# A change to a kernel

A Trainium2 kernel in raw Bass. Each change is traced through the code before it is run; then its result is given, and at the end why.

## The inputs

The reference program's inputs, by name, type and shape:

~~~text
x: float32 [6250, 256]
src: int32 [200000]
dst: int32 [200000]
edge_type_8: int32 [200000]
edge_weight1: float32 [200000, 1]
L0_gnn_weight: float32 [8, 256, 256]
L0_gnn_bias: float32 [256]
L1_gnn_Wq: float32 [256, 256]
L1_gnn_Wk: float32 [256, 256]
L1_gnn_Wv: float32 [256, 256]
L1_gnn_Wp: float32 [256, 256]
L1_gnn_bp: float32 [256]
L1_gnn_ln1_g: float32 [256]
L1_gnn_ln1_b: float32 [256]
L1_gnn_ln2_g: float32 [256]
L1_gnn_ln2_b: float32 [256]
L1_gnn_W1: float32 [256, 1024]
L1_gnn_b1: float32 [1024]
L1_gnn_W2: float32 [1024, 256]
L1_gnn_b2: float32 [256]
~~~

## The kernel

This version passes the check below. Parts that the changes do not touch are left out, as marked.

~~~python
from contextlib import ExitStack
import numpy as np
import concourse.bass as bass
from concourse import mybir
F32 = mybir.dt.float32
BF16 = mybir.dt.bfloat16
I32 = mybir.dt.int32
I16 = mybir.dt.int16
ALU = mybir.AluOpType
ACT = mybir.ActivationFunctionType
AX = mybir.AxisListType
P = 128
N, D, E = 6250, 256, 200000
REL, HEADS = 8, 8
HD = D // HEADS
# ... lines 16 to 35 left out
QUAD = 4
PAIR_T = T // 2
PAIRS = PAIR_T + W - 1
WALK = 2 * PAIRS
QUADS = WALK // QUAD
WALK_G = WALK // P
assert T % 2 == 0 and WALK % QUAD == 0 and WALK % P == 0
AW = D + HEADS
CH = P // HEADS
CHUNKS = WALK // CH
CHQ = CH // QUAD
ROW_RING = 3 * CHQ
ROW = 2 * D + HEADS
LAG_B = 2 * CHQ
# ... lines 50 to 56 left out
SCALE = 1.0 / float(np.sqrt(HD))
class Count:
    def __init__(self, sem):
        self.sem = sem
    def done(self, e, i):
        e.wait_ge(self.sem, i + 1)
    def free(self, e, i, ring):
        if i >= ring:
            e.wait_ge(self.sem, i - ring + 1)
class Chain:
    def __init__(self, e, sem):
        self.e, self.sem, self.n = e, sem, 0
    def __call__(self, ins):
        self.upto(self.add(ins))
    def add(self, ins):
        ins.then_inc(self.sem, 1)
        self.n += 1
        return self.n
# ... lines 75 to 77 left out
def staggered(chain, items, *steps):
    items = list(items)
    done = [[] for _ in steps]
    for n in range(len(items) + len(steps) - 1):
        for k, step in enumerate(steps):
            if 0 <= n - k < len(items):
                if k:
                    chain.upto(done[k - 1][n - k])
                ins = step(items[n - k])
                done[k].append(chain.add(ins) if ins is not None else 0)
    chain.upto(chain.n)
def build(nc, a, out):
    ctx = ExitStack()
    with ctx:
        def sb(name, cols, dt=F32, rows=P):
            return ctx.enter_context(nc.sbuf_tensor(name, [rows, cols], dt))
        def sem(name):
            return ctx.enter_context(nc.semaphore(name))
# ... lines 96 to 105 left out
        node_a = sb("node_a", (W + 1) * AW)
        EDGE_S = 12928
        big = sb("big", W * D + EDGE_S)
        node_b, edge_s = big[:, 0:W * D], big[:, W * D:]
        walk_s = sb("walk_s", 4 * WALK)
# ... lines 111 to 114 left out
        table = sb("table", (BLOCKS - 1) * BT + CC, I32)
        iota_q = sb("iota_q", 512)
        iota_p, neg_p, one_p = sb("iota_p", 1), sb("neg_p", 1), sb("one_p", 1)
        ident = sb("ident", P)
        early = sb("early", P + 512 + 256 + 480)
        ident_b = sb("ident_b", P, BF16)
        STATS = 3
        stats = sb("stats", STATS * 6)
        mv = sb("mv", W * 2)
        mv2 = sb("mv2", 2 * W * 2)
        rstd, nmr = sb("rstd", W), sb("nmr", W)
        pb = ctx.enter_context(nc.psum_tensor("pb", [P, 8, 512], F32))
        class Cut:
            def __init__(self, region):
                self.region, self.at = region, 0
            def __call__(self, cols, dt=F32):
                words = cols if dt in (F32, I32) else -(-cols // 2)
                piece = self.region[:, self.at:self.at + words]
                self.at += words
                assert self.at <= self.region.shape[1]
                return piece if dt == F32 else piece.bitcast(dt)[:, 0:cols]
        cut = Cut(early)
        tri, ones, iota_s = cut(P), cut(512), cut(512, I16)
        bias0 = cut(D)
        cut = Cut(node_a)
# ... lines 140 to 143 left out
        acc = node_a
        acc_w = node_a[:].rearrange("p (w d) -> p w d", w=W + 1)
        acc_q = node_a[:, AW:]
        cut = Cut(edge_s)
# ... lines 148 to 156 left out
        cut = Cut(node_b)
# ... lines 158 to 174 left out
        SUM_ROWS, SUM_HOTS, SORT_HOTS = 4, 5, 8
        sum_rows = node_b[:, 0:SUM_ROWS * 4 * D].rearrange("p (s k n) -> p s k n", s=SUM_ROWS, k=4)
        cut = Cut(walk_s)
# ... lines 178 to 187 left out
        cut = Cut(node_a)
        DIGITS = (P, W)
        sort_rec = cut(T * REC).rearrange("p (j f) -> p j f", f=REC)
        sort_pos, sort_mask, sort_cum, sort_dig = (cut(T) for _ in range(4))
        cut = Cut(walk_s)
        sort_idx = cut(T, I32)
        sort_tot, sort_offs, sort_end = cut(P), cut(P), cut(P)
        unsorted = sb("unsorted", 1, I32)
        cut = Cut(edge_s)
        wqkv = cut(KC * 3 * D).rearrange("p (k n) -> p k n", k=KC)
        x1t = cut(2 * D).rearrange("p (s k n) -> p s k n", s=2, k=KC)
        kv_out = cut(2 * 2 * D).rearrange("p (s n) -> p s n", s=2)
        cut = Cut(node_b)
        recs = cut(WALK_G * P * REC).rearrange("p (g e f) -> p g e f", g=WALK_G, e=P)
        pen_out = cut(WALK_G * PENS, BF16).rearrange("p (g n) -> p g n", g=WALK_G)
        cut = Cut(edge_s)
        UG = -(-PAIR_T // P)
        pair_row, w_row, w_tmp, dst_i = cut(WALK), cut(WALK), cut(WALK), cut(WALK)
        u_row = cut(UG * P)
        pair_col, odd_col, u_col, t_col = cut(WALK_G), cut(WALK_G), cut(UG), cut(WALK_G)
        u_item, odd_i = cut(UG), cut(WALK_G, I32)
        u_int, t_int = cut(UG, I32), cut(WALK_G, I32)
        ends_out = cut(WALK_G * 2).rearrange("p (g f) -> p g f", f=2)
        ends_pad = cut(2)
        ends_in = cut(SPAN * 2).rearrange("p (k f) -> p k f", f=2)
        cont, whole = cut(SPAN), cut(SPAN)
        carry_out = cut(4 * SPAN)
        rows = big[:, 0:ROW_RING * QUAD * ROW].rearrange("p (s k n) -> p s k n", s=ROW_RING, k=QUAD)
        cut = Cut(big[:, ROW_RING * QUAD * ROW:])
# ... lines 217 to 222 stand in the diff
        factor = cut(HEADS)
        off_e = sb("off_e", QUAD * P, BF16)
# ... lines 225 to 231 stand in the diff
        lead_hot, lead_off = sb("lead_hot", LEADS), sb("lead_off", LEADS)
        sel_h, sel_c = sb("sel_h", HEADS), sb("sel_c", 2 * SPAN)[:].rearrange("p (s c) -> p s c", s=2)
        sel_t = sb("sel_t", P, rows=HEADS)
        cut = Cut(edge_s)
        wp = cut(KC * D).rearrange("p (k n) -> p k n", k=KC)
        w1 = cut(KC * FFN).rearrange("p (k n) -> p k n", k=KC)
        w2 = cut(FC * D).rearrange("p (k n) -> p k n", k=FC)
        vec = {n: cut(D) for n in ("bp", "ln1_g", "ln1_b", "ln2_g", "ln2_b", "b2")}
        b1c = cut(FC)
        att_t = cut(2 * D).rearrange("p (s k n) -> p s k n", s=2, k=KC)
        h1_t = cut(2 * KC * 512).rearrange("p (s k n) -> p s k n", s=2, k=KC)
        hid = [r.rearrange("p (k n) -> p k n", k=FC) for r in (cut(FC * 512), walk_s[:, 0:FC * 512])]
        CHUNK = 8
        recip = sb("recip", CHUNK * HEADS)
        roots_s = sb("roots_s", 2 * 3 * CHUNK)
        class Windows:
            def __init__(self, e, name, n):
                self.e, self.n, self.regs = e, n, [e.alloc_register(f"{name}{k}") for k in range(2 * n)]
            def load(self, q):
                r = self.regs[q % 2 * self.n:(q % 2 + 1) * self.n]
                self.e.reg_load(r, table[0:1, q * self.n:(q + 1) * self.n])
                return [self.e.snap(x, min_val=0, max_val=(W - 1) * AW) for x in r]
        s_meet = sem("s_meet")
        meets = {}
        def meet(e):
            k = meets[e] = meets.get(e, 0) + 1
            e.drain().then_inc(s_meet, 1)
            e.wait_ge(s_meet, 5 * k)
        engines = {n: [] for n in ("sync", "gpsimd", "scalar", "tensor", "vector")}
# ... lines 261 to 290 left out
        def turn_x(e, w):
# ... lines 292 to 294 left out
            for k in range(KC):
                ins = e.transpose(pb[:, 5, k * P:(k + 1) * P], x_in[:, x_slot(w), k * P:(k + 1) * P], ident[:])
# ... lines 297 to 319 left out
        def store_xt(e, n):
            w, half = divmod(n, 2)
# ... lines 322 to 324 left out
        def load_whole(e, to, d, landed):
            whole = d.shape[0] // P // P
            e.dma_start(to.rearrange("p (g e) -> p g e", e=P)[:, 0:whole, :],
                        d[0:whole * P * P].rearrange("(g p e) -> p g e", p=P, e=P)).then_inc(landed, 16)
        def load_rest(e, to, d, landed):
            v = to.rearrange("p (g e) -> p g e", e=P)
# ... lines 331 to 356 left out
        def make_consts(e):
# ... lines 358 to 360 left out
            c(e.memset(ident[:], 0.0))
            c(e.affine_select(out=ident[:], in_=ident[:], compare_op=ALU.not_equal, fill=1.0, base=0,
# ... lines 363 to 371 left out
            c(e.tensor_copy(ident_b[:], ident[:]))
# ... lines 373 to 380 left out
        def edges_float(e):
# ... lines 382 to 403 left out
            for src, sh, ms, to, one in ((c_c, None, P - 1, loc_c, 1),
                                         (pos_c, 8, None, hi_c, 0), (pos_c, None, 255, lo_c, 0)):
                c(e.tensor_copy(int_c, src))
                if sh is not None:
# ... lines 408 to 410 left out
                c(e.tensor_scalar(to, int_c, float(one), None, ALU.add))
        PACK_BANKS = (0, 1, 6, 7)
        def edges_turn(e):
# ... lines 414 to 421 left out
            for n, (v, g0) in enumerate(packs):
                if n >= 4:
                    e.wait_ge(s_cols, n - 3)
                for g in range(g0, min(g0 + 4, RAW_G)):
                    ins = e.transpose(pb[:, PACK_BANKS[n % 4], (g - g0) * P:(g - g0 + 1) * P],
                                      turned[v][1].rearrange("p (g e) -> p g e", e=P)[:, g, :], ident[:])
# ... lines 428 to 437 left out
        def edges_cols(e):
# ... lines 439 to 446 left out
            e.dma_start(bias0, a["L0_gnn_bias"].rearrange("(a d) -> a d", a=1).to_broadcast([P, D]))\
# ... lines 448 to 452 left out
            for n, (v, g0) in enumerate(packs):
                e.wait_ge(s_turned, n + 1)
                cols = min(T - g0 * P, 512)
                to = turned[v][2]
                e.activation(to[:, g0 * P:g0 * P + cols], pb[:, PACK_BANKS[n % 4], 0:cols], ACT.Copy)\
# ... lines 458 to 474 left out
        def order_io(e):
            for n, (src, _) in enumerate(passes):
# ... lines 477 to 480 left out
        def order_rank(e):
            c = Chain(e, s_sv)
            for n, digits in enumerate(DIGITS):
# ... lines 484 to 497 left out
                c(e.tensor_tensor(sort_offs[:, 0:digits], sort_end[:, 0:digits], pb[:, 1, 0:digits], ALU.subtract))
# ... lines 499 to 501 left out
                for d in range(digits):
                    c(e.tensor_scalar(sort_mask, sort_dig, float(d), None, ALU.is_equal))
                    c(e.tensor_tensor_scan(sort_cum, ones[:, 0:1].to_broadcast([P, T]), sort_mask,
# ... lines 505 to 508 left out
        def order_count(e):
            for n, digits in enumerate(DIGITS):
# ... lines 511 to 514 left out
        def order_move(e):
            for n, (_, to) in enumerate(passes):
                e.wait_ge(s_ranked, n + 1)
                for j in range(T):
                    e.indirect_dma_start(to.rearrange("t (e f) -> (t e) f", f=REC),
                                         bass.IndirectOffsetOnAxis(ap=sort_idx[:, j:j + 1], axis=0),
# ... lines 521 to 528 left out
        built, weighed, moved, kept, perms, placed, got, carried, parted = (Count(sem("s_" + n)) for n in (
            "built", "weighed", "moved", "kept", "perms", "placed", "got", "carried", "parted"))
        hot, summed, added = (Count(sem(n)) for n in ("s_hot", "s_summed", "s_added"))
# ... lines 532 to 540 left out
        def sealing(t, lag):
            b, r = divmod(t - lag, BT)
# ... lines 543 to 557 left out
        def l0_gather(e):
# ... lines 559 to 562 left out
            for i in range(ITEMS):
                q, k = divmod(i, 4)
# ... lines 565 to 567 left out
                e.indirect_dma_start(sum_rows[:, q % SUM_ROWS, k, :], None, xt_table,
                                     bass.IndirectOffsetOnAxis(ap=idx_all[:, i:i + 1], axis=0))\
                    .then_inc(s_rows[q % SUM_ROWS], 16)
        def l0_scalar(e):
            def weigh(t):
                built.done(e, t)
                moved.free(e, t, SORT_HOTS)
                for v, byte in enumerate((lo_c, hi_c, loc_c)):
                    ins = e.activation(hot_v[:, t % SORT_HOTS, v, :], hot_q[:, t % SORT_HOTS, :], ACT.Copy,
                                       scale=byte[:, t:t + 1])
# ... lines 578 to 587 left out
            def slot(t):
# ... lines 589 to 591 left out
                if b is not None:
                    keep(b)
                b = sealing(t, 20)
                if b is not None and b < BLOCKS - 1:
# ... lines 596 to 610 left out
        def l0_tensor(e):
# ... lines 612 to 620 left out
            def turn_pos(b):
                n = tiles_of(b)
                e.wait_ge(s_pos, b + 1)
                e.transpose(ps_pos[:, 0:n], pos_r[0:n, b % 2, :], ident[0:n, 0:n]).then_inc(s_post, 1)
            def sort(t):
                b, u = divmod(t, BT)
# ... lines 627 to 631 left out
                vals = hot_v[:, t % SORT_HOTS, :, :].rearrange("p v q -> p (v q)")
                e.matmul(pb[:, 0, 0:3 * P], hot_c[:, t % SORT_HOTS, 0:P], vals, start=(u == 0), stop=last,
                         skip_group_check=True)
                ins = e.matmul(pb[0:COLS - P, 1, 0:3 * P], hot_c[:, t % SORT_HOTS, P:COLS], vals, start=(u == 0),
                               stop=last, skip_group_check=True)
                ins.then_inc(moved.sem, 1)
            def place(b):
# ... lines 639 to 645 left out
                for to, terms in ((ps_idx, ((lo, 0), (hi, 1))), (ps_loc, ((loc, 0),))):
                    for n, (v, m) in enumerate(terms):
                        e.matmul(to, kept_b[:, 0, v], perm_b[:, m, 0, :], start=(n == 0), stop=False,
                                 skip_group_check=True)
                        e.matmul(to, kept_b[0:R, 1, v], perm_b[0:R, m, 1, :], start=False, stop=False,
                                 skip_group_check=True)
                        ins = e.matmul(to, before[:, v], part_perm[:, m, :], start=False, stop=(n == len(terms) - 1),
                                       skip_group_check=True)
# ... lines 654 to 660 left out
            def slot(t):
# ... lines 662 to 664 left out
                if b is not None:
                    place(b)
                b = sealing(t, 18)
                if b is not None and b < BLOCKS - 1:
# ... lines 669 to 694 left out
            def total(i):
                q, k = divmod(i, 4)
# ... lines 697 to 699 left out
                added.free(e, i, SUM_BANKS)
# ... lines 701 to 707 left out
        def l0_vector(e):
            win = Windows(e, "l0_win", QUAD)
            here = e.alloc_register("l0_base")
            c = Chain(e, s_rank)
            at = {}
# ... lines 713 to 728 left out
            def offsets(b):
# ... lines 730 to 737 left out
                c(e.tensor_tensor(new_w, pages, pages0, ALU.subtract))
                c(e.tensor_tensor_scan(end, ones[:, 0:W], new_w, 0.0, ALU.add, ALU.add))
                c.add(e.scalar_tensor_tensor(part_w, pages0, -float(P), then, ALU.mult, ALU.add))
                c(e.tensor_tensor(start_w, end, new_w, ALU.subtract))
# ... lines 742 to 749 left out
                c.add(e.tensor_tensor(diag_w[0:W, 0, :], ident[0:W, 0:W], new_w[0:W, :], ALU.mult))
                c(e.tensor_tensor(diag_w[0:W, 1, :], ident[0:W, 0:W], start_w[0:W, :], ALU.mult))
# ... lines 752 to 756 left out
                c.add(e.tensor_tensor(dest[:, b, :], dest[:, b, :], col_win, ALU.subtract))
# ... lines 758 to 785 left out
            def finish(b):
# ... lines 787 to 795 left out
                c.add(e.tensor_scalar(table[0:1, bass.ds(base_of(b), CC)], ps_wrow, float(W - 1), float(AW),
# ... lines 797 to 814 left out
            def hots(t):
                k = t % SORT_HOTS
                moved.free(e, t, SORT_HOTS)
# ... lines 818 to 820 left out
            def permute(b):
# ... lines 822 to 831 left out
                e.tensor_scalar(stay_b, ident[0:W, 0:W], stay[0:W, b:b + 1], None, ALU.mult).then_inc(perms.sem, 1)
            def collect(b):
                placed.done(e, b)
                at_b = base_of(b)
                e.tensor_copy(idx_all[:, bass.ds(at_b, CC)], ps_idx)
                e.tensor_copy(loc_all[:, bass.ds(at_b, CC)], ps_loc).then_inc(got.sem, 1)
            def slot(t):
# ... lines 839 to 841 left out
                if b is not None:
                    permute(b)
                b = sealing(t, 14)
                if b is not None:
                    collect(b)
                rank_part(t)
            def add(i):
                if i % QUAD == 0:
                    for k, w in enumerate(win.load(i // QUAD)):
                        at[i + k] = w
                summed.done(e, i)
                added.free(e, i, 1)
                to = acc[:, bass.ds(at[i], D)]
                e.tensor_tensor(to, to, pb[:, SUM_AT + i % SUM_BANKS, 0:D], ALU.add).then_inc(added.sem, 1)
# ... lines 856 to 873 left out
            for i in range(ITEMS):
                got.done(e, block_of(i))
                summed.free(e, i, SUM_HOTS)
# ... lines 877 to 895 left out
        def mid_io(e):
            e.wait_ge(s_xpad, 1)
            for k, ws in enumerate(chunks):
# ... lines 899 to 904 left out
            for n, name in enumerate(("L1_gnn_Wq", "L1_gnn_Wk", "L1_gnn_Wv")):
# ... lines 906 to 915 left out
        def mid_vector(e):
            c = Chain(e, s_n1)
            e.memset(x1[:, W - 1, :], 0.0).then_inc(s_xpad, 1)
            c(e.memset(acc_w[:, :, D:AW], 0.0))
# ... lines 920 to 942 left out
        def mid_tensor(e):
            def turn(w):
# ... lines 945 to 947 left out
                for k in range(KC):
                    ins = e.transpose(pb[:, w % 2, k * P:(k + 1) * P], x1[:, w, k * P:(k + 1) * P], ident[:])
                ins.then_inc(s_nt, 1)
            e.wait_ge(s_wq, 48)
            turn(0)
            for w in range(W):
                if w + 1 < W:
                    turn(w + 1)
# ... lines 956 to 992 left out
        def walk_io(e):
# ... lines 994 to 996 left out
            e.dma_start(u_col[:, 0:g].unsqueeze(2), last[0:g * P, :].rearrange("(g p) n -> p g n", p=P),
# ... lines 998 to 1014 left out
        def walk_gather(e):
# ... lines 1016 to 1022 left out
            for g in range(WALK_G):
                e.indirect_dma_start(recs[:, g, :, :].rearrange("p e f -> p (e f)"), None, edge_table,
                                     bass.IndirectOffsetOnAxis(ap=t_int[:, g:g + 1], axis=0))\
                    .then_inc(s_recin, 16)
        def walk_vector(e):
# ... lines 1028 to 1051 left out
            c(e.tensor_reduce(sel_h[:], ident[:].rearrange("p (c h) -> p h c", h=HEADS), AX.X, ALU.add))
            c(e.tensor_reduce(sel_c[:, 0, 0:CH], ident[:].rearrange("p (c h) -> p c h", h=HEADS), AX.X, ALU.add))
            c(e.tensor_copy(sel_c[:, 1, 0:CH], sel_c[:, 0, 0:CH][:, ::-1]))
            c(e.tensor_copy(sel_t[:].rearrange("p (c h) -> p c h", h=HEADS),
                            ident[0:HEADS, 0:HEADS].unsqueeze(1).to_broadcast([HEADS, CH, HEADS])))
# ... lines 1057 to 1059 left out
            for b in range(0, WALK, 512):
                n = min(WALK - b, 512)
                c(e.tensor_tensor(w_row[:, b:b + n], pair_row[:, b:b + n], pb[:, b // 512, 0:n], ALU.subtract))
            w_pair = w_row.rearrange("p (i k) -> p i k", k=2)[:, :, 0]
            c(e.tensor_scalar(table[0:1, 0:PAIRS], w_pair[0:1, :], float(AW), None, ALU.mult))
# ... lines 1065 to 1081 left out
            c(e.tensor_scalar(pen_out[:, :, 1:P], flag[:, :, 1:P], 1.0, -LOW, ALU.subtract, ALU.mult))
            for k in range(2):
                c(e.tensor_tensor(flag, node, ends_out[:, :, k:k + 1].to_broadcast([P, WALK_G, P]), ALU.is_equal))
                c(e.tensor_scalar(pen_out[:, :, P + 2 + k * P:P + 2 + (k + 1) * P], flag, 1.0, -LOW,
                                  ALU.subtract, ALU.mult))
# ... lines 1087 to 1097 left out
            c(e.tensor_scalar(base[:, 0, 1:SPAN], con[:, 1:SPAN], 1.0, -LOW, ALU.subtract, ALU.mult))
            c(e.tensor_scalar(base[:, 1, 1:CH], con[:, 1:CH][:, ::-1], 1.0, -LOW, ALU.subtract, ALU.mult))
            c(e.tensor_tensor(step[:, 0, 1:SPAN], con[:, 1:SPAN], who[:, 0:CH], ALU.mult))
            c(e.tensor_tensor(step[:, 1, 1:CH], con[:, 1:CH][:, ::-1], who[:, 1:CH][:, ::-1], ALU.mult))
            c(e.tensor_scalar(step[:, 0, 1:SPAN], step[:, 0, 1:SPAN], 1.0, -LOW, ALU.subtract, ALU.mult))
            c(e.tensor_scalar(step[:, 1, 1:CH], step[:, 1, 1:CH], 1.0, -LOW, ALU.subtract, ALU.mult))
            e.sem_inc(s_carry, 1)
        def walk_tensor(e):
            def spread(col, n):
                for g in range(n):
                    ins = e.matmul(pb[:, g // 4, (g % 4) * P:(g % 4 + 1) * P], col[:, g:g + 1].to_broadcast([P, P]),
                                   ident[:], start=True, stop=True)
                return ins
            e.wait_ge(s_ucol, 1)
            spread(u_col, UG).then_inc(s_urow, 1)
            e.wait_ge(s_tcol, 1)
            spread(t_col, WALK_G).then_inc(s_trow, 1)
            e.wait_ge(s_recin, 16 * WALK_G)
            for g in range(WALK_G):
                if g >= 4:
                    e.wait_ge(s_recc, 3 * (g - 3))
                for f in (DST, SRC, WGT):
                    ins = e.transpose(pb[:, 4 + g % 4, f * P:(f + 1) * P], recs[:, g, :, f], ident[:])
                ins.then_inc(s_rect, 1)
        def walk_scalar(e):
            for g in range(WALK_G):
                e.wait_ge(s_rect, g + 1)
                for f, to in ((DST, dst_i), (SRC, src_i), (WGT, wgt_i)):
                    e.activation(to[:, g * P:(g + 1) * P], pb[:, 4 + g % 4, f * P:(f + 1) * P], ACT.Copy)\
                        .then_inc(s_recc, 1)
        phase(sync=walk_io, gpsimd=walk_gather, vector=walk_vector, tensor=walk_tensor, scalar=walk_scalar)
        s_kv = [sem(f"s_kv{k}") for k in range(ROW_RING)]
        x_spread, x_off, x_hot_t, x_q, x_mul, x_red, x_score = (Count(sem("s_x_" + n)) for n in (
# ... lines 1131 to 1142 stand in the diff
        def chunk_at(n, lag):
            g, r = divmod(n - lag, CHQ)
            return g if r == 0 and 0 <= g < CHUNKS else None
        def at_quad(n):
# ... lines 1147 to 1153 stand in the diff
                e.dma_start(carries[:, g % 2, :], carry_table[g:g + 1, :].to_broadcast([HEADS, 4 * SPAN]))\
                    .then_inc(x_tab[g % 2], 16)
        def tables_in(e, g):
            e.wait_ge(x_tab[g % 2], 16 * (HEADS + 1) * (g // 2 + 1))
        def x_gather(e):
            for q in range(QUADS):
                x_sum.free(e, 2 * q + 1, 2 * ROW_RING)
                for k in range(QUAD):
                    i = q * QUAD + k
                    e.indirect_dma_start(rows[:, q % ROW_RING, k, 0:2 * D], None, kv_table,
                                         bass.IndirectOffsetOnAxis(ap=src_i[:, i:i + 1], axis=0))\
                        .then_inc(s_kv[q % ROW_RING], 16)
        def x_tensor(e):
            win = Windows(e, "x_pwin", 2)
            def spread(q):
                x_off.free(e, q, 1)
                for k in range(QUAD):
                    i = q * QUAD + k
                    ins = e.matmul(pb[:, 4, k * P:(k + 1) * P], dl_b[:, i:i + 1].to_broadcast([P, P]),
                                   ident_b[:], start=True, stop=True)
                ins.then_inc(x_spread.sem, 1)
            def take_q(q):
                at = win.load(q)
                x_hot_t.done(e, q)
                x_mul.free(e, q, 2)
                for k in range(QUAD):
                    ins = e.matmul(pb[:, q % 2 * 2 + k // 2, k % 2 * D:(k % 2 + 1) * D],
                                   hot_t[:, q % 2, k * P:(k + 1) * P], acc_q[:, bass.ds(at[k // 2], D)],
                                   start=True, stop=True)
                ins.then_inc(x_q.sem, 1)
# ... lines 1184 to 1191 stand in the diff
                                       rows[:, q % ROW_RING, i, D:ROW], start=(k == 0), stop=(k == 1))
                    ins.then_inc(x_sum.sem, 1)
            spread(0)
            for n in range(SLOTS):
# ... lines 1196 to 1204 stand in the diff
                    take_q(n)
                g = chunk_at(n, CHQ + 1)
                if g is not None:
                    x_pick.done(e, g)
                    e.matmul(ps_far, ident[0:HEADS, 0:HEADS], carries[:, g % 2, 0:2 * SPAN], start=True, stop=False,
                             skip_group_check=True)
                    e.matmul(ps_far.rearrange("p (s c) -> p s c", s=2)[:, :, 1:SPAN], sel_h[:], picked, start=False,
                             stop=True, skip_group_check=True).then_inc(x_far.sem, 1)
                g = chunk_at(n, CHQ + 2)
                if g is not None:
                    x_chain.done(e, g)
# ... lines 1216 to 1224 stand in the diff
        def x_scalar(e):
            def hot_of(q):
                x_spread.done(e, q)
                x_hot_t.free(e, q, 1)
                e.activation(off_b, pb[:, 4, :], ACT.Abs, bias=neg_p[:]).then_inc(x_off.sem, 1)
                x_off.done(e, q)
                x_q.free(e, q, 2)
                e.activation(hot_t[:, q % 2, :], off_b, ACT.Relu, bias=one_p[:], scale=-1.0).then_inc(x_hot_t.sem, 1)
            def hot_from(q):
                x_hot.free(e, q, 1)
                for k in range(QUAD):
                    i = q * QUAD + k
                    ins = e.activation(off_e[:, k * P:(k + 1) * P], iota_q[:, 0:P], ACT.Abs, bias=dl_f[:, i:i + 1],
                                       scale=-1.0)
                ins.then_inc(x_off_e.sem, 1)
                x_off_e.done(e, q)
                x_sum.free(e, 2 * q + 1, 4)
                e.activation(hot_e[:, q % 2, :], off_e[:], ACT.Relu, bias=one_p[:], scale=-1.0)\
                    .then_inc(x_hot.sem, 1)
            def lead_of(g):
                q = g * CHQ
                x_hot_t.done(e, q)
                x_weight.free(e, g, LEADS)
                e.activation(lead_hot[:, g % LEADS:g % LEADS + 1], hot_t[:, q % 2, 0:1], ACT.Copy)
                e.activation(lead_off[:, g % LEADS:g % LEADS + 1], hot_t[:, q % 2, 0:1], ACT.Identity, bias=one_p[:], scale=-1.0)\
                    .then_inc(x_lead.sem, 1)
            hot_of(0)
            lead_of(0)
            for n in range(SLOTS):
                g = chunk_at(n, LAG_B)
                if g is not None:
                    x_back.done(e, g)
                    at = g * CHQ % ROW_RING
                    x_sum.free(e, 2 * (g * CHQ + CHQ) - 1, 2 * ROW_RING)
                    e.activation(rows[:, at:at + CHQ, :, 2 * D:ROW],
                                 ps_back.rearrange("p (s k h) -> p s k h", s=CHQ, k=QUAD), ACT.Copy)
                    x_scaled.free(e, g, 1)
# ... lines 1262 to 1267 stand in the diff
                if g is not None:
# ... lines 1269 to 1279 stand in the diff
            ats = {}
            def multiply(q):
                x_q.done(e, q)
                e.wait_ge(s_kv[q % ROW_RING], 16 * QUAD * (q // ROW_RING + 1))
                keys = rows[:, q % ROW_RING, :, 0:D].rearrange("p (b k) n -> p b k n", b=2)
                e.tensor_tensor(keys, keys, pb[:, q % 2 * 2:q % 2 * 2 + 2, :].rearrange("p b (k n) -> p b k n", k=2),
                                ALU.mult).then_inc(x_mul.sem, 1)
            def reduce(q):
                x_mul.done(e, q)
                x_score.free(e, q, 2)
                e.tensor_reduce(parts[:, q % 2, :].rearrange("p (k h) -> p k h", h=HEADS),
                                rows[:, q % ROW_RING, :, 0:D].rearrange("p k (h d) -> p k h d", d=HD),
                                AX.X, ALU.add).then_inc(x_red.sem, 1)
            def score_of(q):
                x_red.done(e, q)
                g, s = divmod(q, CHQ)
                x_turn.free(e, g, 2)
                e.scalar_tensor_tensor(score[:, g % 2, s * QUAD * HEADS:(s + 1) * QUAD * HEADS]
                                       .rearrange("p (k h) -> p k h", h=HEADS),
                                       parts[:, q % 2, :].rearrange("p (k h) -> p k h", h=HEADS), SCALE,
# ... lines 1300 to 1316 stand in the diff
                    x_scaled.done(e, q // CHQ)
                to = acc[:, bass.ds(ats[i], AW)]
                e.scalar_tensor_tensor(to, to, same_w[:, i:i + 1], pb[:, 5 + j, 0:AW], ALU.mult, ALU.add)\
                    .then_inc(x_add.sem, 1)
            def within(g):
                tables_in(e, g)
                x_turn.done(e, g)
                c(e.tensor_tensor_scan(fwd[:], pens[:, g % 2, 0:P], ps_turn, LOW, ALU.add, ALU.max))
                c(e.tensor_tensor_scan(top[:, ::-1], pens[:, g % 2, 1:P + 1][:, ::-1], fwd[:, ::-1], LOW,
                                       ALU.add, ALU.max))
                x_far.free(e, g, 1)
                e.tensor_tensor(picked, sel_c[:, :, 0:CH], top[:, 0::P - 1][:, ::-1].unsqueeze(2).to_broadcast([P, 2, CH]),
                                ALU.mult).then_inc(x_pick.sem, 1)
            def chain(g):
                x_far.done(e, g)
                x_given.free(e, g, 2)
                x_chain.free(e, g, 1)
                e.tensor_tensor_scan(chain_out[:, g % 2, :], carries[:, g % 2, 2 * SPAN:], ps_far,
# ... lines 1335 to 1373 stand in the diff
                g = chunk_at(n, CHQ + 2)
                if g is not None:
# ... lines 1376 to 1383 stand in the diff
        f_att, f_turn, f_turned, f_proj, f_z, f_h1, f_w1, f_gelu, f_w2, f_y, f_out = (
            Count(sem("s_f_" + n)) for n in ("att", "turn", "turned", "proj", "z", "h1", "w1", "gelu", "w2", "y",
                                             "out"))
        s_store = sem("s_store")
        groups = [list(range(w, min(w + 4, W))) for w in range(0, W, 4)]
        STEPS = len(chunks) + 4
        def chunk(n):
            return chunks[n] if 0 <= n < len(chunks) else []
        def groups_of(n):
            return [g for g, ws in enumerate(groups) if ws[0] in chunk(n)]
        turns = {}
        for n in range(STEPS):
            for key in [("h1", w) for w in chunk(n - 2)] + [("att", w) for w in chunk(n)]:
                turns[key] = len(turns)
        def f_io(e):
            def load_x1(k):
                lo, hi = chunks[k][0], chunks[k][-1] + 1
                e.dma_start(x1[:, lo:hi, :], x1_store[lo * P:hi * P, :].rearrange("(w p) d -> p w d", p=P))\
                    .then_inc(s_xall[k], 16)
            e.dma_start(wp, a["L1_gnn_Wp"].rearrange("(k p) n -> p k n", p=P)).then_inc(s_fw0, 16)
            for n in vec:
                e.dma_start(vec[n], a["L1_gnn_" + n].rearrange("(a d) -> a d", a=1).to_broadcast([P, D]))\
                    .then_inc(s_fw0, 16)
            load_x1(0)
            e.dma_start(w1, a["L1_gnn_W1"].rearrange("(k p) n -> p k n", p=P)).then_inc(s_fw, 16)
            e.dma_start(b1c, a["L1_gnn_b1"].rearrange("(k p) -> p k", p=P), allow_slow_non_contiguous=True)\
                .then_inc(s_fw, 16)
            e.dma_start(w2, a["L1_gnn_W2"].rearrange("(k p) n -> p k n", p=P)).then_inc(s_fw, 16)
            for k in range(1, len(chunks)):
# ... lines 1413 to 1417 left out
        def f_vector(e):
# ... lines 1419 to 1437 left out
            def roots(n):
                now = [(k, ws) for k, ws in enumerate((chunk(n), chunk(n - 2), chunk(n - 3))) if ws]
# ... lines 1440 to 1461 left out
            def attention(ws):
                n = len(ws)
                den = recip[:, 0:n * HEADS]
                c(e.tensor_scalar(den.rearrange("p (w h) -> p w h", h=HEADS), acc_w[:, ws[0]:ws[-1] + 1, D:AW],
                                  1e-30, None, ALU.max))
                c(e.reciprocal(den, den))
                for i, w in enumerate(ws):
                    v = z(w).rearrange("p (h d) -> p h d", h=HEADS)
                    e.tensor_tensor(v, v, den[:, i * HEADS:(i + 1) * HEADS].unsqueeze(2)
                                    .to_broadcast([P, HEADS, HD]), ALU.mult).then_inc(f_att.sem, 1)
# ... lines 1472 to 1499 left out
        def f_tensor(e):
            e.wait_ge(s_fw0, 16 * (1 + len(vec)))
            def turn(what, w):
                t = turns[what, w]
                f_turned.free(e, t, 2)
                for k in range(KC):
                    ins = e.transpose(pb[:, t % 2, k * P:(k + 1) * P], acc_w[:, w, k * P:(k + 1) * P], ident[:])
                ins.then_inc(f_turn.sem, 1)
            def net_in(g):
                ws = groups[g]
                cols = len(ws) * P
                for w in ws:
                    f_h1.done(e, w)
                    turn("h1", w)
                f_turned.done(e, turns["h1", ws[-1]])
                for f in range(FC):
                    m = g * FC + f
                    f_gelu.free(e, m, 2)
# ... lines 1518 to 1521 left out
            def net_out(g):
                f_gelu.done(e, g * FC + FC - 1)
                for i, w in enumerate(groups[g]):
                    f_y.free(e, w, 2)
# ... lines 1526 to 1529 left out
            def project(ws):
                for i, w in enumerate(ws):
                    for v in ws[i:i + 2] if i == 0 else ws[i + 1:i + 2]:
                        f_att.done(e, v)
                        turn("att", v)
                    f_turned.done(e, turns["att", w])
                    f_z.free(e, w, 2)
# ... lines 1537 to 1551 left out
        def f_scalar(e):
            e.wait_ge(s_fw, 48)
            def net(g):
                ws = groups[g]
                cols = len(ws) * P
                for i, w in enumerate(ws):
                    t = turns["h1", w]
                    f_turn.done(e, t)
                    f_w1.free(e, g * FC + FC - 1, 2 * FC)
# ... lines 1561 to 1563 left out
                for f in range(FC):
# ... lines 1565 to 1567 left out
                    e.activation(hid[g % 2][:, f, 0:cols], pb[:, 4 + (g * FC + f) % 2, 0:cols], ACT.Gelu,
                                 bias=b1c[:, f:f + 1]).then_inc(f_gelu.sem, 1)
            for n in range(STEPS):
                for g in groups_of(n - 2):
                    net(g)
                for w in chunk(n):
                    t = turns["att", w]
                    f_turn.done(e, t)
                    f_proj.free(e, w, 2)
# ... lines 1577 to 1584 left out
        def run(e, name):
            for todo in engines[name]:
                if todo is not None:
# ... lines 1588 to 1621 left out
~~~

## The check

Each version is built for the chip and then run in the instruction-level simulator with its race detector on. The run must end, and the outputs must be finite and agree with the reference within bounds. A version can fail by a data race, a semaphore race, a deadlock, NaN or inf, wrong values, a read of memory that it has not written, or a refusal by the build. The simulator fills memory that was never written with NaN and refuses most reads of bytes that still belong to an earlier tile.

## Change 1, to the kernel above

~~~diff
--- before.py
+++ after.py
@@ -217,6 +217,7 @@
         parts = cut(2 * QUAD * HEADS).rearrange("p (s n) -> p s n", s=2)
         picked, spans = cut(2 * CH).rearrange("p (s c) -> p s c", s=2), cut(2 * CH)
         far = cut(2)
+        neg_id = cut(P)
         cut = Cut(early)
         hot_e = cut(2 * QUAD * P).rearrange("p (s n) -> p s n", s=2)
         off_b = cut(QUAD * P, BF16)
@@ -225,7 +226,7 @@
         hot_t = sb("hot_t", 2 * QUAD * P)[:].rearrange("p (s n) -> p s n", s=2)
         score = sb("score", 2 * P)[:].rearrange("p (s n) -> p s n", s=2)
         fwd, top, peak = (sb(n, P) for n in ("fwd", "top", "peak"))
-        below, expo = sb("below", P + 1), sb("expo", P + 1)
+        expo = sb("expo", P + 1)
         pens = sb("pens", 2 * PENS, BF16)[:].rearrange("p (s n) -> p s n", s=2)
         carries = sb("carries", 2 * 4 * SPAN, rows=HEADS)[:].rearrange("p (s n) -> p s n", s=2)
         chain_out = sb("chain_out", 2 * 2 * SPAN, rows=HEADS)[:].rearrange("p (s n) -> p s n", s=2)
@@ -1131,12 +1132,12 @@
             "spread", "off", "hot_t", "q", "mul", "red", "score"))
         x_off_e = Count(sem("s_x_off_e"))
         x_tab = [sem("s_x_tab0"), sem("s_x_tab1")]
-        x_turn, x_pick, x_far, x_chain, x_given, x_below, x_exp, x_back, x_weight, x_lead, x_scaled = (
-            Count(sem("s_c_" + n)) for n in ("turn", "pick", "far", "chain", "given", "below", "exp", "back",
+        x_turn, x_pick, x_far, x_chain, x_given, x_peak, x_below, x_exp, x_back, x_weight, x_lead, x_scaled = (
+            Count(sem("s_c_" + n)) for n in ("turn", "pick", "far", "chain", "given", "peak", "below", "exp", "back",
                                              "weight", "lead", "scaled"))
         x_hot, x_msg, x_sum, x_add = (Count(sem("s_x_" + n)) for n in ("hot", "msg", "sum", "add"))
         s_ck = sem("s_ck")
-        ps_turn, ps_back = pb[:, 7, 0:P], pb[:, 7, P:2 * P]
+        ps_turn, ps_back = pb[:, 7, 0:P], pb[:, 6, 512 - P:512]
         ps_far, ps_given = pb[0:HEADS, 7, 2 * P:2 * P + 2 * SPAN], pb[:, 7, 2 * P + 40:2 * P + 40 + 2 * SPAN]
         ps_grow = pb[:, 7, 2 * P + 80:2 * P + 80 + HEADS]
         SLOTS = QUADS + LAG_B + 1
@@ -1147,7 +1148,7 @@
             return n if 0 <= n < QUADS else None
         def x_tables(e):
             for g in range(CHUNKS):
-                x_below.free(e, g, 2)
+                x_peak.free(e, g, 2)
                 for h in range(HEADS):
                     e.dma_start(pens[h::HEADS, g % 2, :], pen_table[g * CH:(g + 1) * CH, :]).then_inc(x_tab[g % 2], 16)
                 x_chain.free(e, g, 2)
@@ -1184,8 +1185,12 @@
             def scatter(q):
                 x_hot.done(e, q)
                 x_msg.done(e, q)
+                if q % CHQ == 0:
+                    x_weight.done(e, q // CHQ)
                 for j in range(2):
                     x_add.free(e, 2 * q + j, 2)
+                    if j == 1 and q % CHQ == CHQ - 1 and q < QUADS - 1:
+                        x_weight.done(e, q // CHQ + 1)
                     for k in range(2):
                         i = 2 * j + k
                         ins = e.matmul(pb[:, 5 + j, 0:AW], hot_e[:, q % 2, i * P:(i + 1) * P],
@@ -1196,9 +1201,10 @@
                 g = chunk_at(n, CHQ + 1)
                 if g is not None:
                     x_score.done(e, g * CHQ + CHQ - 1)
-                    x_below.free(e, g, 1)
+                    x_exp.free(e, g, 1)
                     x_weight.free(e, g, 1)
-                    e.transpose(ps_turn, score[:, g % 2, :], ident[:]).then_inc(x_turn.sem, 1)
+                    e.matmul(ps_turn, score[:, g % 2, :], ident[:], start=True, stop=True,
+                             skip_group_check=True).then_inc(x_turn.sem, 1)
                 if at_quad(n + 1) is not None:
                     spread(n + 1)
                 if at_quad(n) is not None:
@@ -1216,9 +1222,15 @@
                     e.matmul(ps_given, sel_t[:], chain_out[:, g % 2, :], start=True, stop=True).then_inc(x_given.sem, 1)
                 g = chunk_at(n, CHQ + 3)
                 if g is not None:
+                    x_peak.done(e, g)
+                    e.matmul(ps_turn, neg_id, peak[:], start=False, stop=True, skip_group_check=True)\
+                        .then_inc(x_below.sem, 1)
                     x_exp.done(e, g)
                     e.matmul(ps_grow, expo[0:HEADS, P:P + 1].to_broadcast([HEADS, P]), ident[0:HEADS, 0:HEADS],
                              start=True, stop=True)
+                    if g:
+                        x_msg.done(e, g * CHQ - 1)
+                        x_add.done(e, 2 * (g * CHQ - 1) - 1)
                     e.transpose(ps_back, expo[:, 0:P], ident[:]).then_inc(x_back.sem, 1)
                 if at_quad(n - LAG_B) is not None:
                     scatter(n - LAG_B)
@@ -1262,6 +1274,8 @@
                     x_lead.done(e, g)
                     e.activation(factor, ps_grow, ACT.Identity, bias=lead_off[:, g % LEADS:g % LEADS + 1],
                                  scale=lead_hot[:, g % LEADS:g % LEADS + 1]).then_inc(x_weight.sem, 1)
+                if at_quad(n + 1 - LAG_B) is not None:
+                    hot_from(n + 1 - LAG_B)
                 if at_quad(n + 1) is not None:
                     hot_of(n + 1)
                 g = chunk_at(n + 1, 0)
@@ -1269,11 +1283,11 @@
                     lead_of(g)
                 g = chunk_at(n, CHQ + 3)
                 if g is not None:
+                    x_peak.done(e, g)
+                    x_back.free(e, g, 1)
+                    e.activation(expo[:, P:P + 1], peak[:, 0:1], ACT.Exp, bias=far[:, 0:1], scale=-1.0)
                     x_below.done(e, g)
-                    x_back.free(e, g, 1)
-                    e.activation(expo[:], below[:], ACT.Exp).then_inc(x_exp.sem, 1)
-                if at_quad(n + 1 - LAG_B) is not None:
-                    hot_from(n + 1 - LAG_B)
+                    e.activation(expo[:, 0:P], ps_turn, ACT.Exp).then_inc(x_exp.sem, 1)
         def x_vector(e):
             win = Windows(e, "x_vwin", 2)
             c = Chain(e, s_ck)
@@ -1300,17 +1314,20 @@
                                        wgt_i[:, q * QUAD:(q + 1) * QUAD].unsqueeze(2).to_broadcast([P, QUAD, HEADS]),
                                        ALU.mult, ALU.add).then_inc(x_score.sem, 1)
             def messages(q):
-                g = q // CHQ
+                g, s = divmod(q, CHQ)
                 x_weight.done(e, g)
+                if q:
+                    x_sum.done(e, 2 * q - 1)
                 e.wait_ge(s_kv[q % ROW_RING], 16 * QUAD * (q // ROW_RING + 1))
                 vals = rows[:, q % ROW_RING, :, D:2 * D].rearrange("p k (h d) -> p k h d", h=HEADS)
-                e.tensor_tensor(vals, vals, rows[:, q % ROW_RING, :, 2 * D:ROW].unsqueeze(3)
-                                .to_broadcast([P, QUAD, HEADS, HD]), ALU.mult).then_inc(x_msg.sem, 1)
+                weights = ps_back[:, s * QUAD * HEADS:(s + 1) * QUAD * HEADS].rearrange("p (k h) -> p k h", h=HEADS)
+                e.tensor_tensor(vals, vals, weights.unsqueeze(3).to_broadcast([P, QUAD, HEADS, HD]), ALU.mult)\
+                    .then_inc(x_msg.sem, 1)
+            def targets(q):
+                for k, w in enumerate(win.load(q)):
+                    ats[2 * q + k] = w
             def add(q, j):
                 i = 2 * q + j
-                if j == 0:
-                    for k, w in enumerate(win.load(q)):
-                        ats[2 * q + k] = w
                 x_sum.done(e, i)
                 x_add.free(e, i, 1)
                 if q % CHQ == 0 and j == 0:
@@ -1335,39 +1352,37 @@
                                      chain_out[:, (g + 1) % 2, CH:SPAN], ALU.add, ALU.max).then_inc(x_chain.sem, 1)
             def peaks(g):
                 x_given.done(e, g)
+                x_exp.free(e, g, 1)
                 c(e.tensor_tensor(spans.rearrange("p (s c) -> p s c", s=2), sel_c[:, :, 0:CH],
                                   ps_given.rearrange("p (s c) -> p s c", s=2)[:, :, 0:CH], ALU.mult))
                 c(e.tensor_reduce(far, spans.rearrange("p (s c) -> p s c", s=2), AX.X, ALU.add))
                 c(e.scalar_tensor_tensor(peak[:], pens[:, g % 2, P + 2:2 * P + 2], far[:, 0:1], top[:],
                                          ALU.add, ALU.max))
-                c(e.scalar_tensor_tensor(peak[:], pens[:, g % 2, 2 * P + 2:3 * P + 2], far[:, 1:2], peak[:],
-                                         ALU.add, ALU.max))
-                x_exp.free(e, g, 1)
-                e.tensor_tensor(below[:, P:P + 1], far[:, 0:1], peak[:, 0:1], ALU.subtract)
-                e.tensor_tensor(below[:, 0:P], ps_turn, peak[:], ALU.subtract).then_inc(x_below.sem, 1)
+                e.scalar_tensor_tensor(peak[:], pens[:, g % 2, 2 * P + 2:3 * P + 2], far[:, 1:2], peak[:],
+                                       ALU.add, ALU.max).then_inc(x_peak.sem, 1)
             def rescale(g):
                 x_weight.done(e, g)
                 x_add.free(e, 2 * g * CHQ, 1)
-                at = win.load(g * CHQ)[0]
-                to = acc[:, bass.ds(at, AW)]
+                to = acc[:, bass.ds(ats[2 * g * CHQ], AW)]
                 vals, dens = to[:, 0:D].rearrange("p (h d) -> p h d", h=HEADS), to[:, D:AW]
                 e.tensor_tensor(vals, vals, factor.unsqueeze(2).to_broadcast([P, HEADS, HD]), ALU.mult)
                 e.tensor_tensor(dens, dens, factor, ALU.mult).then_inc(x_scaled.sem, 1)
+            c(e.tensor_scalar(neg_id, ident[:], -1.0, None, ALU.mult))
             for n in range(SLOTS + 1):
                 if at_quad(n - 1) is not None:
                     multiply(n - 1)
+                if at_quad(n - 2) is not None:
+                    score_of(n - 2)
                 g = chunk_at(n, CHQ + 3)
                 if g is not None:
                     peaks(g)
                 g = chunk_at(n, LAG_B + 1)
                 if g is not None:
                     rescale(g)
-                if at_quad(n - LAG_B - 1) is not None:
-                    add(n - LAG_B - 1, 0)
                 if at_quad(n - 1) is not None:
                     reduce(n - 1)
                 if at_quad(n - LAG_B - 1) is not None:
-                    add(n - LAG_B - 1, 1)
+                    add(n - LAG_B - 1, 0)
                 g = chunk_at(n, CHQ + 1)
                 if g is not None:
                     within(g)
@@ -1376,8 +1391,10 @@
                     chain(g)
                 if at_quad(n - LAG_B) is not None:
                     messages(n - LAG_B)
-                if at_quad(n - 1) is not None:
-                    score_of(n - 1)
+                if at_quad(n - LAG_B - 1) is not None:
+                    add(n - LAG_B - 1, 1)
+                if at_quad(n - LAG_B) is not None:
+                    targets(n - LAG_B)
         phase(sync=x_tables, gpsimd=x_gather, scalar=x_scalar, tensor=x_tensor, vector=x_vector)
         s_fw0, s_fw = sem("s_fw0"), sem("s_fw")
         s_fc, s_rooted, s_vars = sem("s_fc"), sem("s_rooted"), sem("s_vars")
~~~

### Trace

1. Hunks in order.
- `neg_id = cut(P)` is added behind `far` in `big`.
- `below` is removed.
- Semaphore `x_peak` is added.
- `ps_back` moves from bank 7 to bank 6, columns 384:512.
- `x_tables` frees `pens` on `x_peak`.
- `scatter` gains two kinds of `x_weight` wait.
- `ps_turn` becomes a matmul with `start=True`, gated by `x_exp.free`.
- A second matmul on `ps_turn`, `start=False`, subtracts `peak`. `ps_back` gains `x_msg` and `x_add` waits.
- Scalar moves `hot_from` earlier and splits the exp in two.
- `messages` reads `ps_back` directly and waits on `x_sum`.
- `targets` takes over the register loads.
- `peaks` signals `x_peak`; `rescale` uses `ats`.
- The vector order changes, and `neg_id` is computed once.

2. Space for `neg_id`. CHQ=4, ROW_RING=12, ROW=520, so `rows` takes 12\*4\*520=24960 words. If W=ceil(6250/128)=49 (its line is left out), `big` has 12544+12928=25472 words, leaving 512. The cuts are 64+32+32+2+128=258, which fits. Vector writes `neg_id` through `c(...)` before its loop. Tensor reads it only after `x_peak.done(e, g)`, a later increment on vector, so the write precedes the read.

3. Bank 6 now holds `ps_back` and the j=1 sum (columns 0:264). Can `transpose(ps_back)` for g=1 in slot 11 meet a reader? It waits for `x_msg.done(3)`, the last vector read of old weights, and for `x_add.done(5)`, which is add(2,1), the last read of the sum. The scalar reader of the old `ps_back` had incremented `x_weight` for g=0, and `messages(3)` required that. No reader remains.

4. Can scatter's j=1 matmul meet the scalar copy of `ps_back` for chunk 1? In slot 11, scatter(3) has j=1, q%4==3 and waits `x_weight.done(1)`, whose increment follows the scalar reads. For q=0, `x_weight.done(0)` precedes both banks. For middle quads, `messages(q)` waits for sum 2q-1 and scatter(q) waits for msg q, so the direct reads alternate with writes. For the last quad, `q < QUADS - 1` drops a wait for a chunk that does not exist. `start=True` on the sum clears bits, not data, so `ps_back` keeps its data.

5. Does the new waiting deadlock? Around slot 11: tensor needs msg 3 and add 5 from vector slot 11. Vector needs `x_given` 1 (tensor slot 10), sum 4 and sum 5 (scatter(2), tensor slot 10), and weight 0. All are earlier. Tensor then waits in scatter(3) for weight 1, which scalar makes at the start of slot 12. It needs `x_back` 1, already issued by tensor in slot 11, and `x_scaled` 0 from vector slot 9. Scalar's slot 11 needs spread(12), issued by tensor before scatter(3), and sum 5 for hot_from(4). Exp(1) needs peak 1 and below 1, both before the transpose. Vector slot 12 needs weight 1 and sum 7, which then exist. No cycle appears.

6. The score and register moves. score_of(3) runs in vector slot 5, before within(0) and after reduce(3) of slot 4; tensor's slot 5 wait `x_score.done(3)` is met. `parts` has two slots: reduce(q) waits for score q-2, done one slot before. targets(4) runs in slot 12, rescale(1) in slot 13, so `ats[8]` is set. add(3,1) in slot 12 precedes both. The parity pair of registers for quad q is reloaded by quad q+2, after add(q,1).

7. `pens` and `far`. The last reader of `pens` is the second peak instruction, which carries `x_peak`, so the free is sound. Scalar reads `far` and `peak` until the exp; `peaks(g+1)` waits `x_exp.free(e, g, 1)`, ahead of its writes. Scalar's new operands are SBUF `[P,1]` bias and PSUM input, both legal.

8. Bank 7 accesses between engines. Turn(g) waits for exp g-1 and weight g-1; far waits for pick; given waits for chain; the subtract waits for peak; exp waits for below; grow waits for exp; the next turn waits for weight. Every access pair in the bank is separated.

9. Does the subtract really accumulate onto the turned scores? List bank 7 tensor writes for g=0:
- Slot 5: `e.matmul(ps_turn, score..., start=True, ...)`, columns 0:128, sets the bits.
- Slot 5: `ps_far`, `start=True`, partitions 0:8. The Trainium skill's PSUM page states that such a matmul clears bits over the whole 2 KiB bank in each 32-partition quadrant written. Quadrant 0 loses the `ps_turn` bits.
- Slot 6: `e.matmul(ps_given, sel_t[:], ..., start=True, stop=True)`, 128 partitions. All four quadrants of bank 7 lose their bits; only the columns of `ps_given` are set again.
- Slot 7: `e.matmul(ps_turn, neg_id, peak[:], start=False, ...)`. Columns 0:128 have clear bits, so the matmul overwrites.

10. Can anything set the bits again between slots 5 and 7? `spread` writes bank 4, `take_q` banks 0 to 3, `scatter` banks 5 and 6. Vector and scalar do not set these bits. `ps_given` precedes the subtract by necessity: `peaks` waits `x_given.done`, and the subtract waits `x_peak.done`. Therefore `ps_turn` ends as `-peak`, on every schedule and in every chunk. Different columns do not help, since the clear is bank-wide. The existing far pair is safe only because its two matmuls are adjacent.

11. Consequence. `expo[:, 0:P]` becomes exp(-peak) instead of exp(score-peak). Every edge of a node in a chunk gets the same weight, so the score vanishes from the softmax. The result is finite for moderate peaks. Padding entries with a very low peak could give inf, but the lines building `wgt_i` penalties are left out.

12. Weighing. The ordering, space and deadlock questions close. The certain fault is the lost has-written state of `ps_turn`, which no race detector reports, and `skip_group_check=True` asks for no check of the group. The forecast is wrong attention weights, seen in comparison with the reference; inf from padding is the lesser possibility.

Verdict before the run: it gives wrong values (chance of passing: 10 in 100).

### Result

The version produced NaN or inf.

~~~text
NonfiniteError: dt.float32@pb_set+3584:[[4096, 128], [1, 128]]_acted has 2048 nonfinite elements, 12.5%
~~~

## Trying a fix

Step 9 found it: offset 3584 is 7*512, so the message names `ps_turn` entering the second `ACT.Exp`. Overwritten by `-peak`, it overflows where peaks are very low. 2048 of 16384 elements match 256 edges by eight heads, and step 11 had allowed inf.

~~~diff
--- before.py
+++ after.py
@@ -1213,5 +1213,5 @@
                 if g is not None:
                     x_pick.done(e, g)
-                    e.matmul(ps_far, ident[0:HEADS, 0:HEADS], carries[:, g % 2, 0:2 * SPAN], start=True, stop=False,
+                    e.matmul(ps_far, ident[0:HEADS, 0:HEADS], carries[:, g % 2, 0:2 * SPAN], start=False, stop=False,
                              skip_group_check=True)
                     e.matmul(ps_far.rearrange("p (s c) -> p s c", s=2)[:, :, 1:SPAN], sel_h[:], picked, start=False,
@@ -1220,5 +1220,6 @@
                 if g is not None:
                     x_chain.done(e, g)
-                    e.matmul(ps_given, sel_t[:], chain_out[:, g % 2, :], start=True, stop=True).then_inc(x_given.sem, 1)
+                    e.matmul(ps_given, sel_t[:], chain_out[:, g % 2, :], start=False, stop=True,
+                             skip_group_check=True).then_inc(x_given.sem, 1)
                 g = chunk_at(n, CHQ + 3)
                 if g is not None:
~~~

Each chunk's `ps_turn` matmul covers 128 partitions and clears bank 7. The far and given columns are disjoint, so their first writes without a start overwrite, and the turned scores keep their bits until the subtract. `ps_grow` may still clear, since it follows the subtract and precedes the next turn. No wait or space changes. The remaining risk is a second fault hidden by the first, such as a race in the moved bank 6 work. Chance of passing: 85 in 100.

The patched version passed the check.

The pass confirms that `peak` is now subtracted from turned scores whose bits survive; the patched version was not run on a chip. The patch cures the fault and gives up no part of the change and no overlap. `ps_grow` keeps its `start=True` safely, after the subtraction. Which edges the 2048 elements belong to rests on left-out lines and stays open; neither hunk was tested alone.

## Why change 1 failed

The deciding rule comes from the Trainium skill's PSUM page: a first matmul clears the written bits, not the data, of the whole 2 KiB bank in every quadrant that it writes, and a matmul without the start then overwrites. Before the change vector subtracted `peak` into `below`, so nothing accumulated onto `ps_turn` and its data was enough. By the same page a chip overwrites too, so it would be harmed (not run).

The trace in hindsight. Steps 9 and 10 reached the cause. Step 11 rightly limits "The result is finite for moderate peaks" and leaves inf as a possibility for padding, because penalty lines are left out. Step 12 and the verdict ranked the symptoms wrongly: step 12 calls inf "the lesser possibility".

The printed code pointed the other way. Each `peak` is at least the edge's own score, since `fwd`, `top` and `peak` are built with `ALU.max`, so the intended exponent never exceeds zero by more than rounding. Once the score is lost, that bound is gone, and any peak under about -88 overflows. Masking by `LOW` runs through the code, which made extreme scores a live question. The check failed on an intermediate activation, before any comparison of outputs.

The recount of space in step 2 (258 of 512 words, for W=49) and the slot numbers in step 9 hold. The patched version kept the order and waits that steps 3 to 8 traced, and it passed.

To carry over. When a change accumulates onto a PSUM region with `start=False`, list every `start=True` write to that bank and quadrant since the region's own first matmul; a transpose of 1- or 2-byte elements clears the bits too, whatever its flag. If the lost term was what kept an exponent at or below zero, ask whether the exponent can now overflow, since a check may stop there before it compares any output.
